# A change to a kernel

A Trainium2 kernel in raw Bass. Each change is traced through the code before it is run; then its result is given, and at the end why.

## The inputs

From the reference program:

~~~python
kernel_name = 'mk_adj_seq_d1_adj_128_027991'
_drawn_inputs = setup_inputs
def setup_inputs(seed: int = 0):
    np.random.seed(seed)
    _w = jnp.asarray
    def _rec_inputs():
        import jax
        import jax.numpy as jnp
        _gk = jax.random.key(seed)
        x = -0.003407 + 1.001 * jax.random.normal(jax.random.fold_in(_gk, 1), (3327, 128), jnp.float32)
        _a = jax.random.bernoulli(jax.random.fold_in(_gk, 2), 0.00120228, (3327, 3327))
        adj = _a.astype(jnp.int32)
        return x, adj
    x, adj = _rec_inputs()
    def _L0_gnn_setup():
        import jax, jax.numpy as jnp
        import numpy as np
        LAYER_IDX = 2
        T = 5
        K = 2
        EXP_DILATION = False
        QUANTILES = (0.25, 0.5, 0.75)
        SELF_RATIO = 0.5
        USE_SELF = True
        RESIDUAL = True
        key = jax.random.key(seed)
        kx, ka, kw = jax.random.split(key, 3)
        N, D = (1024, 128)
        x = jax.random.normal(kx, (N, D), dtype=jnp.float32)
        A = (jax.random.uniform(ka, (N, N)) < 0.05).astype(jnp.int32)
        W = jax.random.normal(kw, (D, D), dtype=jnp.float32) / np.sqrt(D).astype(np.float32)
        b = jnp.zeros((D,), dtype=jnp.float32)
        return {'x': x, 'A': A, 'W': W, 'b': b}
    _L0_gnn_all = _L0_gnn_setup()
    _L0_gnn_in = {k: v for k, v in _L0_gnn_all.items() if k in ('W', 'b', )}
    del _L0_gnn_all
    return {
        "x": x,
        "adj": adj,
        "L0_gnn_W": _L0_gnn_in["W"],
        "L0_gnn_b": _L0_gnn_in["b"],
    }
def setup_inputs(seed=0):
    import zlib
    import numpy as np
    out = dict(_drawn_inputs(seed))
    spreads = {'L0_gnn_b': (0.0, 0.1)}
    factors = {}
    for name, (base, spread) in spreads.items():
        noise = np.random.default_rng([zlib.crc32(name.encode()), seed]).standard_normal(out[name].shape)
        drawn = base * np.exp(spread * noise) if base else spread * noise
        out[name] = jnp.asarray(drawn.astype(out[name].dtype))
    for name, factor in factors.items():
        out[name] = (out[name] * factor).astype(out[name].dtype)
    return out
~~~

## The kernel

This version passes the check below. Parts that the changes do not touch are left out, as marked.

~~~python
from contextlib import ExitStack
import concourse.bass as bass
import numpy as np
from concourse import mybir
F32 = mybir.dt.float32
BF16 = mybir.dt.bfloat16
I32 = mybir.dt.int32
U32 = mybir.dt.uint32
ALU = mybir.AluOpType
ACT = mybir.ActivationFunctionType
AX = mybir.AxisListType
P = 128
GT = 6
RING = 6
BANKS = 3
AHEAD = 1
CHUNK = 3
BITS = 16
TOP = 16
LEVELS = 3
SLOTS = 12
MID = 32
BIG = float(np.finfo(np.float32).max)
NOROW = 8192
THIRD_HALF = float(np.float32(0.5) * np.float32(1.0 / 3.0))
EXPONENT = 0x7F800000
def build(nc, x, adj, W, b, flag_rows, out):
    N, D = x.shape
    assert D == P
    NW = -(-N // BITS)
    assert NW <= 256 and 8 + BITS <= 24
    NP = NW * BITS
    NT = -(-N // P)
    LAST = N - P
    NG = NT // GT
    TT = NT - NG * GT
    assert 0 < TT <= CHUNK and GT % CHUNK == 0 and GT == RING and GT % BANKS == 0 and NG >= 3
    NC = GT // CHUNK
    NF = (LEVELS + 1) * TOP + 3
    SUM = (LEVELS + 1) * TOP
    with ExitStack() as ctx:
        def sb(name, shape, dt):
            return ctx.enter_context(nc.sbuf_tensor(name, shape, dt))
        def psum(name, shape, dt=F32):
            return ctx.enter_context(nc.psum_tensor(name, shape, dt))
        def sem(name):
            return ctx.enter_context(nc.semaphore(name))
# ... lines 48 to 59 left out
        before = sb("before", [P, P], BF16)
# ... lines 61 to 67 left out
        pads = sb("pads", [P, 2, D], F32)
# ... lines 69 to 87 left out
        flags = sb("flags", [P, 3, GT], BF16)
        mid_here = sb("mid_here", [P, 1], F32)
        mid_before = sb("mid_before", [P, 1], BF16)
        place = sb("place", [P, 3, GT], F32)
        hot = sb("hot", [P, 2, GT, P], BF16)
        hot_mid = sb("hot_mid", [P, GT, MID], BF16)
        hotT = sb("hotT", [P, 2, GT * P], F32)
        exponent = sb("exponent", [P, 2, LEVELS * TOP], I32)
        col_base = sb("col_base", [P, 2, TOP], F32)
        cand = sb("cand", [P, 2, LEVELS * TOP], F32)
        cand_rest = sb("cand_rest", [P, LEVELS * TOP], F32)
        top_a = sb("top_a", [P, 8], F32)
        top_b = sb("top_b", [P, TOP], F32)
        gone = sb("gone", [P, 2], F32)
        odd = sb("odd", [P, 1], F32)
        kept = sb("kept", [P, TOP], F32)
        keys = sb("keys", [P, SLOTS], F32)
        keys0 = sb("keys0", [P, SLOTS], F32)
        missing = sb("missing", [P, SLOTS], F32)
        idx = sb("idx", [P, SLOTS], U32)
        idx_tail = sb("idx_tail", [P, SLOTS], U32)
        w_low = sb("w_low", [P, 2, 2], F32)
        ga_all = sb("ga", [P, SLOTS, D], F32)
        ga_tail = sb("ga_tail", [P, SLOTS, D], F32)
        gb = sb("gb", [P, SLOTS, D], F32)
        agg = sb("agg", [P, 2, D], F32)
        combT = sb("combT", [P, CHUNK * P], F32)
        res = sb("res", [P, NC, CHUNK, D], F32)
        mid = sb("mid", [MID, NF], F32)
        mid_exp = sb("mid_exp", [MID, LEVELS * TOP], I32)
# ... lines 118 to 155 left out
        ps_hotT = psum("ps_hotT", [P, 1024], BF16)
        ps_comb = psum("ps_comb", [P, 512])
# ... lines 158 to 173 left out
        s_sq = sem("adj_squared")
# ... lines 175 to 179 left out
        s_comp = sem("blocks_filled")
        s_idx = sem("indices_ready")
        s_pads = sem("pads_written")
        s_go = sem("gathers_issued")
        s_gath = sem("rows_gathered")
        s_gath_tail = sem("tail_rows_gathered")
        s_agg = sem("agg_ready")
        s_hps = sem("hotT_in_psum")
        s_hT = sem("hotT_copied")
        s_cps = sem("comb_in_psum")
        s_comb = sem("comb_copied")
        s_ops = sem("out_in_psum")
        s_res = sem("result_ready")
# ... lines 193 to 218 left out
        def groups(eng, front):
            front(0, GT, 0)
            front(1, GT, 1)
            with eng.Fori(2, NG) as g:
                front(g, GT, 2)
            front(NG, TT, 2)
        @block.sync
        def _(sp):
            def load(g, i, wait):
                if wait:
                    sp.wait_ge(s_sq, g * GT + (i + 1 - RING))
                t = g * GT + i
                src = adj[LAST:N, :] if isinstance(g, int) and t == NT - 1 else adj[bass.ds(t * P, P), :]
                sp.dma_start(adj_ring[i % RING][:, 0:N], src).then_inc(s_adj[i % RING], 16)
            def front(g, tiles, older):
                for i in range(tiles):
                    load(g, i, wait=older > 0)
                    if older == 0 and i == 0:
                        sp.dma_start(w_in[:], W).then_inc(s_wb, 16)
                        sp.dma_start(b_row[:], b.rearrange("(a d) -> a d", a=1)).then_inc(s_wb, 16)
                        sp.dma_start(b_col[:], b.rearrange("(d a) -> d a", a=1)).then_inc(s_wb, 16)
            groups(sp, front)
            sp.wait_ge(s_sln, 1)
            n_slow = sp.value_load(slow_n[0:1, 0:1], min_val=0, max_val=N)
            with sp.If(n_slow > 0):
                sp.dma_start(flag_rows[0:(NT - 1) * P].rearrange("(t p) -> p t", p=P),
                             slow_i[:, 0:NT - 1], allow_slow_non_contiguous=True).then_inc(s_slsc, 16)
                sp.dma_start(flag_rows[(NT - 1) * P:N].rearrange("(p a) -> p a", a=1),
                             slow_i[NT * P - N:P, NT - 1:NT], allow_slow_non_contiguous=True).then_inc(s_slsc, 16)
                sp.wait_ge(s_mwr, 16)
                sp.wait_ge(s_slsc, 32)
                sp.dma_start(slow_row, flag_rows.rearrange("(a n) -> a n", a=1)).then_inc(s_slin, 16)
                sp.dma_start(xT, x.rearrange("n d -> d n"), allow_slow_non_contiguous=True).then_inc(s_slin, 16)
                sp.wait_ge(s_slin, 32)
                with sp.Fori(0, N) as r:
                    is_slow = sp.value_load(slow_row[0:1, bass.ds(r, 1)], min_val=0, max_val=1)
                    with sp.If(is_slow > 0):
                        sp.dma_start(a_row[:, 0:N], adj[bass.ds(r, 1), :].broadcast_to([P, N])).then_inc(s_ra, 16)
                        sp.wait_ge(s_ro, 1)
                        sp.sem_clear(s_ro)
                        sp.dma_start(out[bass.ds(r, 1), :].rearrange("a d -> d a"), out_col[:],
                                     allow_slow_non_contiguous=True).then_inc(s_rw, 16)
                        sp.wait_ge(s_rw, 16)
                        sp.sem_clear(s_rw)
        @block.gpsimd
        def _(pool):
            steps = [0]
            def step(ins):
                steps[0] += 1
                ins.then_inc(s_pool_step, 1)
                pool.wait_ge(s_pool_step, steps[0])
            step(nc.gpsimd.memset(ident[:], 0.0))
            step(nc.gpsimd.affine_select(out=ident[:], in_=ident[:], compare_op=ALU.not_equal, fill=1.0, base=0,
# ... lines 272 to 275 left out
            step(nc.gpsimd.iota(word_no[:], [[1, NW]], base=0, channel_multiplier=0,
                                allow_small_or_imprecise_dtypes=True))
            nc.gpsimd.memset(ones_f[:], 1.0).then_inc(s_const, 1)
            step(nc.gpsimd.iota(dest_no[:], [[1, P]], base=1, channel_multiplier=0,
                                allow_small_or_imprecise_dtypes=True))
# ... lines 281 to 286 left out
            step(nc.gpsimd.iota(row_code[:, :, 1], [[0, NT]], base=0, channel_multiplier=1,
                                allow_small_or_imprecise_dtypes=True))
            step(nc.gpsimd.iota(row_code[:, NT - 1:NT, 1], [[0, 1]], base=LAST % 64, channel_multiplier=1,
                                allow_small_or_imprecise_dtypes=True))
            step(nc.gpsimd.memset(counts_here[:], 1.0))
            step(nc.gpsimd.memset(counts_here[0:NT * P - N, NT - 1:NT], 0.0))
            step(nc.gpsimd.memset(pads[:, 0, :], -BIG))
            step(nc.gpsimd.memset(pads[:, 1, :], BIG))
            step(nc.gpsimd.memset(ga_all[:], 0.0))
            step(nc.gpsimd.memset(ga_tail[:], 0.0))
            step(nc.gpsimd.memset(gb[:], 0.0))
            step(nc.gpsimd.memset(mid_x[:], 0.0))
            step(nc.gpsimd.iota(spread[:], [[16, 2], [1, 16], [0, 8]], base=0, channel_multiplier=-1,
                                allow_small_or_imprecise_dtypes=True))
            nc.gpsimd.iota(part_i[:], [[0, 1]], base=0, channel_multiplier=1).then_inc(s_const, 1)
            def load_x(g):
                pool.dma_start(x_grp[:], x[bass.ds(g * (GT * P), GT * P), :].rearrange("(t p) d -> p t d", p=P)
                               ).then_inc(s_x, 16)
            def back(g, tiles):
                for c in range(-(-tiles // CHUNK)):
                    pool.wait_ge(s_res, g * NC + (c + 1))
                    pool.sem_inc(s_go, 1)
                    n = min(CHUNK, tiles - c * CHUNK)
                    if tiles == GT:
                        rows = out[bass.ds(g * (GT * P) + c * CHUNK * P, n * P), :]
                        pool.dma_start(rows.rearrange("(t p) d -> p t d", p=P), res[:, c, 0:n, :]).then_inc(s_wr, 16)
                    else:
                        first = (NG * GT) * P
                        pool.dma_start(out[first:LAST + 1, :].rearrange("(t p) d -> p t d", p=P),
                                       res[:, 0, 0:TT - 1, :]).then_inc(s_wr, 16)
                        pool.dma_start(out[LAST + 1:LAST + 113, :], res[1:113, 0, TT - 1, :]).then_inc(s_wr, 16)
                        pool.dma_start(out[LAST + 113:N, :], res[113:P, 0, TT - 1, :]).then_inc(s_wr, 16)
            def front(g, tiles, older):
                if older == 2:
                    back(g - 2, GT)
                    load_x(g - 1)
                tail = tiles < GT
                if not tail and older:
                    pool.wait_ge(s_agg, g)
                    pool.sem_inc(s_go, 1)
                nc.gpsimd.tensor_copy((ga_tail if tail else ga_all)[:, SLOTS - 2:SLOTS, :], pads[:]).then_inc(s_pads, 1)
                pool.wait_ge(s_idx, g + 1)
                pool.wait_ge(s_pads, g + 1)
                pool.sem_inc(s_go, 1)
                for s in range(SLOTS):
                    nc.gpsimd.indirect_dma_start(
                        (ga_tail if tail else ga_all)[:, s, :], None, x,
                        bass.IndirectOffsetOnAxis(ap=(idx_tail if tail else idx)[:, s:s + 1], axis=0),
                        bounds_check=N - 1, oob_is_err=False).then_inc(s_gath_tail if tail else s_gath, 16)
            load_x(0)
            pool.dma_start(x_tail[:, 0:TT - 1, :],
                           x[NG * GT * P:(NT - 1) * P, :].rearrange("(t p) d -> p t d", p=P)).then_inc(s_x_tail, 16)
            pool.dma_start(x_tail[:, TT - 1, :], x[LAST:N, :]).then_inc(s_x_tail, 16)
            groups(pool, front)
            pool.wait_ge(s_midx, 1)
            nc.gpsimd.indirect_dma_start(mid_x[:], None, x, bass.IndirectOffsetOnAxis(ap=mid_row[:], axis=0),
                                         bounds_check=N - 1, oob_is_err=False).then_inc(s_mgath, 16)
            pool.wait_ge(s_midx, 2)
            pool.wait_ge(s_mpads, 1)
            for u in range(4):
                nc.gpsimd.indirect_dma_start(mid_g[:, u, :], None, x,
                                             bass.IndirectOffsetOnAxis(ap=mid_idx[:, u:u + 1], axis=0),
                                             bounds_check=N - 1, oob_is_err=False).then_inc(s_mgath, 16)
            back(NG - 1, GT)
            back(NG, TT)
            pool.wait_ge(s_mres, 1)
            pool.wait_ge(s_wr, 16 * (NG * NC + 3))
            nc.gpsimd.indirect_dma_start(out, bass.IndirectOffsetOnAxis(ap=mid_row[:], axis=0), mid_out[:], None,
                                         bounds_check=N - 1, oob_is_err=False).then_inc(s_mwr, 16)
            pool.wait_ge(s_mwr, 16)
        @block.scalar
        def _(act):
            def square(g, i, wait):
                act.wait_ge(s_adj[i % RING], g * 16 + 16)
                if wait:
                    act.wait_ge(s_words, g * GT + (i + 1 - RING))
                else:
                    act.wait_ge(s_vconst, 1)
                nc.scalar.activation(sq_ring[:, i % RING, :], adj_ring[i % RING][:], ACT.Square,
                                     accum_out=row_sum[:, bass.ds(g * GT + i, 1)]).then_inc(s_sq, 1)
            def hot_copy(g, tiles, k):
                act.wait_ge(s_hps, g * 2 + (k + 1))
                if not isinstance(g, int) or g >= 1:
                    act.wait_ge(s_cps, g * NC)
                nc.scalar.activation(hotT[:, k, 0:tiles * P], ps_hotT[:, 0:tiles * P], ACT.Copy).then_inc(s_hT, 1)
            def comb_copy(g, tiles, c):
                n = min(CHUNK, tiles - c * CHUNK) * P
                act.wait_ge(s_cps, g * NC + (c + 1))
                if not (isinstance(g, int) and g == 0 and c == 0):
                    act.wait_ge(s_ops, g * NC + c)
                nc.scalar.activation(combT[:, 0:n], ps_comb[:, 0:n], ACT.Copy).then_inc(s_comb, 1)
            def result_copy(g, tiles, c):
                n = min(CHUNK, tiles - c * CHUNK)
                act.wait_ge(s_ops, g * NC + (c + 1))
                if not isinstance(g, int) or g > 0:
                    act.wait_ge(s_wr, g * (NC * 16))
                nc.scalar.activation(res[:, c, 0:n, :], ps_out[c][:, 0:n * P].rearrange("p (t d) -> p t d", d=D),
                                     ACT.Copy).then_inc(s_res, 1)
            def front(g, tiles, older):
                for i in range(0 if older == 0 else TT, tiles):
                    square(g, i, wait=older > 0)
                    if older == 0 and i == 0:
                        act.wait_ge(s_wps, 1)
                        nc.scalar.activation(wT[:], ps_comb[:, 0:D], ACT.Copy).then_inc(s_wT, 1)
                if tiles == GT:
                    square(g + 1, 0, wait=True)
                if older == 2:
                    comb_copy(g - 2, GT, 0)
                if tiles == GT:
                    for i in range(1, TT):
                        square(g + 1, i, wait=True)
                if older == 2:
                    result_copy(g - 2, GT, 0)
                    comb_copy(g - 2, GT, 1)
                if older:
                    hot_copy(g - 1, GT, 0)
                if older == 2:
                    result_copy(g - 2, GT, 1)
                if older:
                    hot_copy(g - 1, GT, 1)
            groups(act, front)
            for u in range(4):
                last = nc.scalar.activation(mid_g[:, u, :], mid_pads[:], ACT.Copy)
            last.then_inc(s_mpads, 1)
            comb_copy(NG - 1, GT, 0)
            result_copy(NG - 1, GT, 0)
            comb_copy(NG - 1, GT, 1)
            hot_copy(NG, TT, 0)
            result_copy(NG - 1, GT, 1)
            hot_copy(NG, TT, 1)
            comb_copy(NG, TT, 0)
            result_copy(NG, TT, 0)
            act.wait_ge(s_mT, 1)
            for u in range(4):
                h, sh = u // 2, u % 2
                last = nc.scalar.activation(mid_s[:, 0, sh * 8:sh * 8 + 8, h * 16:h * 16 + 16],
# ... lines 423 to 425 left out
        def _(pe):
            pe.wait_ge(s_const, 1)
            pe.wait_ge(s_wb, 48)
            nc.tensor.transpose(ps_comb[:, 0:D], w_in[:], ident[:]).then_inc(s_wps, 1)
            pe.wait_ge(s_vconst, 1)
            def pack(g, i, wait):
                pe.wait_ge(s_sq, g * GT + (i + 1))
                if wait:
                    pe.wait_ge(s_top, g * GT + (i + 1 - BANKS))
                bank = ps_words[i % BANKS][:, 0:NW]
                nc.tensor.matmul(bank, ones_bf[0:1, :], word_no[0:1, :], start=True, stop=False)
                for k in range(BITS):
                    last = nc.tensor.matmul(bank, bit_diag[:, k, :], sq_ring[:, i % RING, k * NW:(k + 1) * NW],
                                            start=False, stop=(k == BITS - 1))
                last.then_inc(s_words, 1)
            def turn_hot(g, tiles, k):
                pe.wait_ge(s_hot, g + 1)
                if not (isinstance(g, int) and g == 0 and k == 0):
                    pe.wait_ge(s_hT, g * 2 + k)
                for i in range(tiles):
                    last = nc.tensor.transpose(ps_hotT[:, i * P:(i + 1) * P], hot[:, k, i, :], ident_bf[:])
                last.then_inc(s_hps, 1)
            def combine(g, tiles, c):
                n = min(CHUNK, tiles - c * CHUNK)
                xs = x_tail if tiles < GT else x_grp
                pe.wait_ge(s_agg, g + 1)
                pe.wait_ge(s_hT, g * 2 + 2)
                if tiles < GT:
                    pe.wait_ge(s_x_tail, 32)
                else:
                    pe.wait_ge(s_x, g * 16 + 16)
                if isinstance(g, int) and g == 0 and c == 0:
                    pe.wait_ge(s_wT, 1)
                else:
                    pe.wait_ge(s_comb, g * NC + c)
                for k in range(2):
                    nc.tensor.matmul(ps_comb[:, 0:n * P], agg[:, k, :], hotT[:, k, c * CHUNK * P:(c * CHUNK + n) * P],
                                     start=(k == 0), stop=False)
                for i in range(n):
                    last = nc.tensor.matmul(ps_comb[:, i * P:(i + 1) * P], xs[:, c * CHUNK + i, :],
                                            half_ident[:], start=False, stop=(i == n - 1))
                last.then_inc(s_cps, 1)
            def project(g, tiles, c):
                n = min(CHUNK, tiles - c * CHUNK)
                xs = x_tail if tiles < GT else x_grp
                if not isinstance(g, int) or g > 0:
                    pe.wait_ge(s_res, g * NC)
                nc.tensor.matmul(ps_out[c][:, 0:n * P], ident[:], xs[:, c * CHUNK:c * CHUNK + n, :].rearrange(
                    "p t d -> p (t d)"), start=True, stop=False)
                pe.wait_ge(s_comb, g * NC + (c + 1))
                for i in range(n):
                    nc.tensor.matmul(ps_out[c][:, i * P:(i + 1) * P], ones_f[0:1, :], b_row[:],
                                     start=False, stop=False)
                    last = nc.tensor.matmul(ps_out[c][:, i * P:(i + 1) * P], combT[:, i * P:(i + 1) * P], wT[:],
                                            start=False, stop=(i == n - 1))
                last.then_inc(s_ops, 1)
            def places(g, tiles):
                pe.wait_ge(s_flags, g + 1)
                nc.tensor.matmul(ps_place[:, :, 0:tiles], before[:], flags[:, :, 0:tiles], start=True, stop=False)
                for d in range(1, tiles):
                    nc.tensor.matmul(ps_place[:, :, d:tiles], ones_bf[:], flags[:, :, 0:tiles - d],
                                     start=False, stop=False)
                for i in range(tiles):
                    last = nc.tensor.matmul(ps_place[:, 2, i:i + 1], ones_bf[:], mid_before[:], start=False,
                                            stop=(i == tiles - 1))
                last.then_inc(s_place, 1)
            def fill_blocks(g, tiles):
                pe.wait_ge(s_hot, g + 1)
                for k in range(2):
                    for i in range(tiles):
                        nc.tensor.matmul(ps_bl[:, k, :], hot[:, k, i, :], high[:, i, 0:SUM + 1],
                                         start=(i == 0), stop=(i == tiles - 1))
                for i in range(tiles):
                    last = nc.tensor.matmul(ps_mid, hot_mid[:, i, :], high[:, i, :], start=(i == 0),
                                            stop=(i == tiles - 1))
                last.then_inc(s_comp, 1)
            def front(g, tiles, older):
                for i in range(0 if older == 0 else AHEAD, tiles):
                    pack(g, i, wait=older > 0 or i >= BANKS)
                places(g, tiles)
                if older == 2:
                    combine(g - 2, GT, 0)
                    project(g - 2, GT, 0)
                if tiles == GT:
                    pack(g + 1, 0, wait=True)
                if older == 2:
                    combine(g - 2, GT, 1)
                if older:
                    turn_hot(g - 1, GT, 0)
                if older == 2:
                    project(g - 2, GT, 1)
                if older:
                    turn_hot(g - 1, GT, 1)
                if tiles == GT:
                    for i in range(1, AHEAD):
                        pack(g + 1, i, wait=True)
                fill_blocks(g, tiles)
            groups(pe, front)
            pe.wait_ge(s_mkeys, 1)
            for h in range(2):
                nc.tensor.matmul(ps_words[0][:, h * TOP:(h + 1) * TOP], spread[:, h, :], mid_top[:],
                                 start=True, stop=True)
            nc.tensor.matmul(ps_words[0][:, 64:64 + MID], ones_f[0:MID, :], mid_ndiag[:], start=True,
                             stop=True).then_inc(s_mspread, 1)
            combine(NG - 1, GT, 0)
            project(NG - 1, GT, 0)
            combine(NG - 1, GT, 1)
            turn_hot(NG, TT, 0)
            project(NG - 1, GT, 1)
            turn_hot(NG, TT, 1)
            combine(NG, TT, 0)
            project(NG, TT, 0)
            pe.wait_ge(s_mgath, 16 * 5)
            pe.wait_ge(s_res, NG * NC)
            for u in range(4):
                last = nc.tensor.transpose(ps_mT[:, u * P:(u + 1) * P], mid_g[:, u, :], ident[:])
            last.then_inc(s_mT, 1)
            nc.tensor.matmul(ps_words[1][:, 0:MID], mid_x[:], half_ident[0:MID, 0:MID], start=True,
                             stop=True).then_inc(s_mxT, 1)
            pe.wait_ge(s_mcomb, 1)
            nc.tensor.matmul(ps_words[2][0:MID, 0:D], mid_t[:, 1, :], wT[:], start=True, stop=False)
            nc.tensor.matmul(ps_words[2][0:MID, 0:D], ones_f[0:1, 0:MID], b_row[:], start=False,
                             stop=True).then_inc(s_mops, 1)
            pe.wait_ge(s_slsum, 1)
            nc.tensor.matmul(ps_small[:, 0:1], ones_f[:], slow_sum[:], start=True, stop=True).then_inc(s_slps, 1)
            pe.wait_ge(s_sln, 1)
            n_slow = pe.value_load(slow_n[0:1, 0:1], min_val=0, max_val=N)
            with pe.If(n_slow > 0):
                pe.wait_ge(s_slin, 32)
                with pe.Fori(0, N) as r:
                    is_slow = pe.value_load(slow_row[0:1, bass.ds(r, 1)], min_val=0, max_val=1)
                    with pe.If(is_slow > 0):
                        pe.wait_ge(s_rc, 1)
                        pe.sem_clear(s_rc)
                        nc.tensor.matmul(ps_out[0][:, 0:1], wT[:], comb_col[:], start=True, stop=True).then_inc(s_rp, 1)
        @block.vector
        def _(dve):
            v = nc.vector
            steps = [0]
            def step(ins):
                steps[0] += 1
                ins.then_inc(s_step, 1)
                dve.wait_ge(s_step, steps[0])
            def restart():
                dve.sem_clear(s_step)
                steps[0] = 0
            def did(ins):
                steps[0] += 1
                ins.then_inc(s_step, 1)
                return steps[0]
            def need(n):
                dve.wait_ge(s_step, n)
            for i in range(RING):
                step(v.memset(adj_ring[i][:, N:NP], 0))
            step(v.memset(mid[:], 0.0))
            step(v.memset(mid_before[:], 0.0))
            step(v.memset(slow[:], 0.0))
            step(v.memset(fields[:], 0.0))
            dve.wait_ge(s_const, 1)
            step(v.tensor_copy(ident_bf[:], ident[:]))
            step(v.tensor_scalar(half_ident[:], ident[:], 0.5, None, ALU.mult))
            for k in range(BITS):
                last = v.tensor_scalar(bit_diag[:, k, :], ident_bf[:], float(2 ** (k + 8)), None, ALU.mult)
            last.then_inc(s_vconst, 1)
            dve.wait_ge(s_const, 2)
# ... lines 591 to 598 left out
            def list_words(g, i):
                dve.wait_ge(s_words, g * GT + (i + 1))
                dve.sem_inc(s_passed, 1)
                bank = ps_words[i % BANKS][:, 0:NW]
                step(v.max(words[:, i, 0:8], bank))
                step(v.match_replace(rest_words[:], words[:, i, 0:8], bank, -1.0))
                v.max(words[:, i, 8:16], rest_words[:]).then_inc(s_top, 1)
            def decode(g, tiles):
                w, lo, rs = words[:, 0:tiles, :], low_i[:, 0:tiles, :], rest[:, 0:tiles, :]
# ... lines 608 to 637 left out
                v.tensor_tensor(flags[:, 2, 0:tiles], li, up, ALU.subtract).then_inc(s_flags, 1)
            def assign(g, tiles):
                dve.wait_ge(s_place, g + 1)
                pl = place[:, :, 0:tiles]
                step(v.scalar_tensor_tensor(out=pl, in0=ps_place[:, :, 0:tiles], scalar=1.0,
                                            in1=flags[:, :, 0:tiles], op0=ALU.add, op1=ALU.mult))
                if not isinstance(g, int) or g > 0:
                    dve.wait_ge(s_hps, g * 2)
                for k in range(2):
                    for i in range(tiles):
                        v.tensor_scalar(hot[:, k, i, :], dest_no[:], place[:, k, i:i + 1], None, ALU.is_equal)
                for i in range(tiles):
                    last = v.tensor_scalar(hot_mid[:, i, :], dest_no[:, 0:MID], place[:, 2, i:i + 1], None,
                                           ALU.is_equal)
                last.then_inc(s_hot, 1)
                here = did(v.tensor_reduce(mid_here[:], flags[:, 2, 0:tiles], AX.X, ALU.add))
                sl = slow[:, bass.ds(g * GT, tiles)]
                step(v.scalar_tensor_tensor(out=sl, in0=place[:, 0, 0:tiles], scalar=float(P), in1=sl,
                                            op0=ALU.is_gt, op1=ALU.max))
                did(v.tensor_tensor(mid_before[:], mid_before[:], mid_here[:], ALU.add))
                step(v.scalar_tensor_tensor(out=sl, in0=place[:, 1, 0:tiles], scalar=float(P), in1=sl,
                                            op0=ALU.is_gt, op1=ALU.max))
                step(v.scalar_tensor_tensor(out=sl, in0=place[:, 2, 0:tiles], scalar=float(MID), in1=sl,
                                            op0=ALU.is_gt, op1=ALU.max))
            def columns(ex, base, cd, hb, number):
                did(v.tensor_scalar(ex, hb.bitcast(I32), 23, None, ALU.logical_shift_right))
                step(v.tensor_scalar(base, number, float(1 - NW * (127 + 8)), None, ALU.add))
                return did(v.scalar_tensor_tensor(
                    out=cd.rearrange("p (l t) -> p l t", t=TOP), in0=ex.rearrange("p (l t) -> p l t", t=TOP),
                    scalar=float(NW), in1=base.unsqueeze(1).broadcast_to([base.shape[0], LEVELS, TOP]),
                    op0=ALU.mult, op1=ALU.add))
            def block_indices(g, tail):
                dve.wait_ge(s_comp, g + 1)
                out_idx = idx_tail if tail else idx
                wl = w_low[:, int(tail), :]
                n = ps_bl[:, 1, SUM:SUM + 1]
                did(v.tensor_tensor(mid[:], mid[:], ps_mid, ALU.add))
                columns(exponent[:, 1, :], col_base[:, 1, :], cand[:, 1, :], ps_bl[:, 1, 0:LEVELS * TOP],
                        ps_bl[:, 1, LEVELS * TOP:SUM])
                both = columns(exponent[:, 0, :], col_base[:, 0, :], cand[:, 0, :], ps_bl[:, 0, 0:LEVELS * TOP],
                               ps_bl[:, 0, LEVELS * TOP:SUM])
                b8 = did(v.max(top_b[:, 0:8], cand[:, 1, :]))
                g0 = did(v.tensor_scalar(gone[:, 0:1], n, 8.0, 3.0, ALU.is_ge, ALU.add))
                need(b8)
                b_rest = did(v.match_replace(cand_rest[:], top_b[:, 0:8], cand[:, 1, :], -1e6))
                need(g0)
                g1 = did(v.scalar_tensor_tensor(out=gone[:, 1:2], in0=n, scalar=10.0, in1=gone[:, 0:1], op0=ALU.is_ge,
                                                op1=ALU.add))
                need(b_rest)
                b16 = did(v.max(top_b[:, 8:16], cand_rest[:]))
                need(both)
                a8 = did(v.max(top_a[:], cand[:, 0, :]))
                need(max(b16, g1))
                kp = did(v.scalar_tensor_tensor(out=kept[:], in0=slot_no[:], scalar=gone[:, 1:2], in1=top_b[:],
                                                op0=ALU.not_equal, op1=ALU.mult))
                od = did(v.scalar_tensor_tensor(out=odd[:], in0=gone[:, 1:2], scalar=-2.0, in1=n, op0=ALU.mult,
                                                op1=ALU.add))
                need(a8)
                ky = did(v.tensor_copy(keys[:, 0:4].rearrange("p (a c) -> p a c", a=2),
                                  top_a[:, 1:7].rearrange("p (a c) -> p a c", a=2)[:, :, 0:2]))
                need(max(kp, od))
                k0 = did(v.tensor_scalar(kept[:, 0:1], kept[:, 0:1], odd[:, 0:1], None, ALU.mult))
                did(v.tensor_scalar(wl[:, 0:1], n, 9.0, THIRD_HALF, ALU.is_ge, ALU.mult))
                need(k0)
                k8 = did(v.max(keys[:, 4:12], kept[:]))
                did(v.tensor_scalar(wl[:, 1:2], n, 9.0, THIRD_HALF, ALU.is_lt, ALU.mult))
                need(k8)
                step(v.tensor_scalar(keys0[:], keys[:], 0.0, -1.0, ALU.max, ALU.add))
                step(v.tensor_scalar(missing[:], keys[:], 0.0, float(NOROW + 1), ALU.is_le, ALU.mult))
                if not tail and (not isinstance(g, int) or g > 0):
                    dve.wait_ge(s_gath, g * (SLOTS * 16))
                v.tensor_tensor(out_idx[:], keys0[:], missing[:], ALU.add).then_inc(s_idx, 1)
            def low_high(dst_lo, dst_hi, a, c):
                if dst_lo is not None:
                    did(v.tensor_tensor(dst_lo, a, c, ALU.min))
                if dst_hi is not None:
                    did(v.tensor_tensor(dst_hi, a, c, ALU.max))
            def layer_done():
                dve.wait_ge(s_step, steps[0])
            def sort_and_pool(g, tail):
                if tail:
                    dve.wait_ge(s_gath_tail, SLOTS * 16)
                else:
                    dve.wait_ge(s_gath, g * (SLOTS * 16) + SLOTS * 16)
                ga = ga_tail if tail else ga_all
                wl = w_low[:, int(tail), :]
                pa = ga[:].rearrange("p (a c) d -> p a c d", c=2)
                pb = gb[:].rearrange("p (a c) d -> p a c d", c=2)
                low_high(pb[:, :, 0, :], pb[:, :, 1, :], pa[:, :, 0, :], pa[:, :, 1, :])
                layer_done()
                qa = ga[:].rearrange("p (q h c) d -> p q h (c d)", q=3, h=2)
                qb = gb[:].rearrange("p (q h c) d -> p q h (c d)", q=3, h=2)
                low_high(qa[:, :, 0, :], qa[:, :, 1, :], qb[:, :, 0, :], qb[:, :, 1, :])
                layer_done()
                la = ga[:].rearrange("p (q l) d -> p q l d", q=3)
                lb = gb[:].rearrange("p (q l) d -> p q l d", q=3)
                low_high(lb[:, :, 1, :], lb[:, :, 2, :], la[:, :, 1, :], la[:, :, 2, :])
                layer_done()
                A, B = ga[:, 4:12, :], gb[:, 4:12, :]
                low_high(None, B[:, 4, :], A[:, 0, :], A[:, 4, :])
                low_high(B[:, 3, :], None, A[:, 3, :], A[:, 7, :])
                low_high(A[:, 1:3, :], A[:, 5:7, :], B[:, 1:3, :], B[:, 5:7, :])
                layer_done()
                low_high(B[:, 2, :], A[:, 4, :], A[:, 2, :], B[:, 4, :])
                low_high(A[:, 3, :], B[:, 5, :], B[:, 3, :], A[:, 5, :])
                layer_done()
                low_high(B[:, 1, :], A[:, 2, :], A[:, 1, :], B[:, 2, :])
                low_high(B[:, 3, :], None, A[:, 3, :], A[:, 4, :])
                low_high(A[:, 5, :], None, B[:, 5, :], A[:, 6, :])
                layer_done()
                if not isinstance(g, int) or g > 0:
                    dve.wait_ge(s_cps, g * NC)
                a0, a1 = agg[:, 0, :], agg[:, 1, :]
                w = THIRD_HALF
                step(v.tensor_scalar(a0, ga[:, 0, :], w, None, ALU.mult))
                step(v.tensor_scalar(a1, B[:, 1, :], wl[:, 0:1], None, ALU.mult))
                step(v.scalar_tensor_tensor(out=a0, in0=gb[:, 1, :], scalar=w, in1=a0, op0=ALU.mult, op1=ALU.add))
                step(v.scalar_tensor_tensor(out=a1, in0=A[:, 2, :], scalar=wl[:, 1:2], in1=a1,
                                            op0=ALU.mult, op1=ALU.add))
                step(v.scalar_tensor_tensor(out=a0, in0=gb[:, 2, :], scalar=w, in1=a0, op0=ALU.mult, op1=ALU.add))
                step(v.scalar_tensor_tensor(out=a1, in0=B[:, 3, :], scalar=w, in1=a1, op0=ALU.mult, op1=ALU.add))
                v.scalar_tensor_tensor(out=a1, in0=A[:, 5, :], scalar=w, in1=a1, op0=ALU.mult,
                                       op1=ALU.add).then_inc(s_agg, 1)
            def front(g, tiles, older):
                restart()
                for i in range(tiles):
                    list_words(g, i)
                decode(g, tiles)
                if older and tiles == GT:
                    sort_and_pool(g - 1, False)
                assign(g, tiles)
                block_indices(g, tiles < GT)
            groups(dve, front)
            n = mid[:, SUM:SUM + 1]
            columns(mid_exp[:], mid_base[:], mid_cand[:], mid[:, 0:LEVELS * TOP], mid[:, LEVELS * TOP:SUM])
            layer_done()
            step(v.max(mid_list[:, 0:8], mid_cand[:]))
            step(v.match_replace(mid_crest[:], mid_list[:, 0:8], mid_cand[:], -1e6))
            step(v.max(mid_list[:, 8:16], mid_crest[:]))
# ... lines 777 to 801 left out
            step(last)
            step(v.tensor_reduce(mid_idxf[:], mid_sel[:], AX.X, ALU.add))
            v.tensor_copy(mid_idx[:], mid_idxf[:]).then_inc(s_midx, 1)
            n_all = ps_words[0][:, 64:64 + MID]
            for q, (edge, op) in enumerate(((13.0, ALU.is_ge), (13.0, ALU.is_lt), (15.0, ALU.is_lt), (15.0, ALU.is_ge))):
                step(v.tensor_scalar(mid_w[:, q, :], n_all, edge, THIRD_HALF, op, ALU.mult))
            sort_and_pool(NG - 1, False)
            sort_and_pool(NG, True)
            dve.wait_ge(s_mS, 1)
            home = [0]
            def lines(buf, start, groups_, gstep, run):
                a = mid_s[:, buf, :, :]
                if groups_ == 1:
                    return a[:, start:start + run, :]
                if run == 1:
                    return a[:, start:start + (groups_ - 1) * gstep + 1:gstep, :]
                end = start + groups_ * gstep
                if end <= TOP:
                    return a[:, start:end, :].rearrange("p (g r) m -> p g r m", g=groups_)[:, :, 0:run, :]
                lead = gstep - run
                return a[:, start - lead:start + (groups_ - 1) * gstep + run, :].rearrange(
                    "p (g r) m -> p g r m", g=groups_)[:, :, lead:gstep, :]
            def layer(pairs, copies):
                src, dst = home[0], 1 - home[0]
                for lo, hi, g_, st, run in pairs:
                    low_high(lines(dst, lo, g_, st, run), lines(dst, hi, g_, st, run),
                             lines(src, lo, g_, st, run), lines(src, hi, g_, st, run))
                for at, g_, st, run in copies:
                    v.tensor_copy(lines(dst, at, g_, st, run), lines(src, at, g_, st, run)).then_inc(s_step, 1)
                    steps[0] += 1
                layer_done()
                home[0] = dst
# ... lines 834 to 922 left out
_INS = ["x", "adj", "L0_gnn_W", "L0_gnn_b"]
def kernel(**inputs):
# ... lines 925 to 928 left out
    for name in _INS:
        a = np.ascontiguousarray(inputs[name])
        arrays[f"in_{name}"] = a
        args.append(nc.dram_tensor(f"in_{name}", a.shape, mybir.dt.from_np(a.dtype), kind="ExternalInput").ap())
    rows, feats = arrays["in_x"].shape
    args.append(nc.dram_tensor("flag_rows", (rows,), I32, kind="Internal").ap())
    args.append(nc.dram_tensor("out_0", (rows, feats), F32, kind="ExternalOutput").ap())
# ... lines 936 to 939 left out
~~~

## The check

Each version is built for the chip and then run in the instruction-level simulator with its race detector on. The run must end, and the outputs must be finite and agree with the reference within bounds. A version can fail by a data race, a semaphore race, a deadlock, NaN or inf, wrong values, a read of memory that it has not written, or a refusal by the build. The simulator fills memory that was never written with NaN and refuses most reads of bytes that still belong to an earlier tile. The race detector takes semaphore waits and drains, with what follows from them, as order. Queue order serves between TensorE's matmuls and transposes, except in the row-tile case below; on another engine it does not order a compute instruction's write after an earlier compute instruction's read, whatever the distance. It also counts as data races, when nothing orders them, two engines on one PSUM bank and 32-partition quadrant, reads included; two matmuls from different row tiles of one tiling mode into one bank and quadrant; and two Pool instructions in which different Q7 cores both read or both write the same 16 partitions, the cores being counted from each operand's start partition. A wait on an engine's compute instruction covers its earlier compute instructions. Most reads of SBUF or PSUM bytes last written under another tensor's name are refused, padding included.

## Change 1, to the kernel above

~~~diff
--- before.py
+++ after.py
@@ -13,7 +13,7 @@
 GT = 6
 RING = 6
 BANKS = 3
-AHEAD = 1
+IN_FLIGHT = 3
 CHUNK = 3
 BITS = 16
 TOP = 16
@@ -91,7 +91,7 @@
         place = sb("place", [P, 3, GT], F32)
         hot = sb("hot", [P, 2, GT, P], BF16)
         hot_mid = sb("hot_mid", [P, GT, MID], BF16)
-        hotT = sb("hotT", [P, 2, GT * P], F32)
+        hotT = sb("hotT", [P, 2, 2, GT * P], F32)
         exponent = sb("exponent", [P, 2, LEVELS * TOP], I32)
         col_base = sb("col_base", [P, 2, TOP], F32)
         cand = sb("cand", [P, 2, LEVELS * TOP], F32)
@@ -106,9 +106,11 @@
         missing = sb("missing", [P, SLOTS], F32)
         idx = sb("idx", [P, SLOTS], U32)
         idx_tail = sb("idx_tail", [P, SLOTS], U32)
-        w_low = sb("w_low", [P, 2, 2], F32)
-        ga_all = sb("ga", [P, SLOTS, D], F32)
-        ga_tail = sb("ga_tail", [P, SLOTS, D], F32)
+        w_new = sb("w_new", [P, 2], F32)
+        w_low = sb("w_low", [P, 2], F32)
+        gathered = sb("gathered", [P, SLOTS, D], F32)
+        gathered_tail = sb("gathered_tail", [P, SLOTS, D], F32)
+        ga = sb("ga", [P, SLOTS, D], F32)
         gb = sb("gb", [P, SLOTS, D], F32)
         agg = sb("agg", [P, 2, D], F32)
         combT = sb("combT", [P, CHUNK * P], F32)
@@ -183,6 +185,7 @@
         s_go = sem("gathers_issued")
         s_gath = sem("rows_gathered")
         s_gath_tail = sem("tail_rows_gathered")
+        s_first = sem("slots_read")
         s_agg = sem("agg_ready")
         s_hps = sem("hotT_in_psum")
         s_hT = sem("hotT_copied")
@@ -225,8 +228,8 @@
         @block.sync
         def _(sp):
             def load(g, i, wait):
-                if wait:
-                    sp.wait_ge(s_sq, g * GT + (i + 1 - RING))
+                if wait or i >= IN_FLIGHT:
+                    sp.wait_ge(s_sq, g * GT + (i + 1 - IN_FLIGHT))
                 t = g * GT + i
                 src = adj[LAST:N, :] if isinstance(g, int) and t == NT - 1 else adj[bass.ds(t * P, P), :]
                 sp.dma_start(adj_ring[i % RING][:, 0:N], src).then_inc(s_adj[i % RING], 16)
@@ -292,9 +295,9 @@
             step(nc.gpsimd.memset(counts_here[0:NT * P - N, NT - 1:NT], 0.0))
             step(nc.gpsimd.memset(pads[:, 0, :], -BIG))
             step(nc.gpsimd.memset(pads[:, 1, :], BIG))
-            step(nc.gpsimd.memset(ga_all[:], 0.0))
-            step(nc.gpsimd.memset(ga_tail[:], 0.0))
-            step(nc.gpsimd.memset(gb[:], 0.0))
+            for slots in (gathered, gathered_tail):
+                step(nc.gpsimd.memset(slots[:], 0.0))
+                step(nc.gpsimd.tensor_copy(slots[:, SLOTS - 2:SLOTS, :], pads[:]))
             step(nc.gpsimd.memset(mid_x[:], 0.0))
             step(nc.gpsimd.iota(spread[:], [[16, 2], [1, 16], [0, 8]], base=0, channel_multiplier=-1,
                                 allow_small_or_imprecise_dtypes=True))
@@ -317,22 +320,23 @@
                         pool.dma_start(out[LAST + 1:LAST + 113, :], res[1:113, 0, TT - 1, :]).then_inc(s_wr, 16)
                         pool.dma_start(out[LAST + 113:N, :], res[113:P, 0, TT - 1, :]).then_inc(s_wr, 16)
             def front(g, tiles, older):
+                tail = tiles < GT
+                slots, indices, landed = (gathered_tail, idx_tail, s_gath_tail) if tail else (gathered, idx, s_gath)
+                if older and not tail:
+                    pool.wait_ge(s_first, g)
+                    pool.sem_inc(s_go, 1)
+                    nc.gpsimd.tensor_copy(slots[:, SLOTS - 2:SLOTS, :], pads[:]).then_inc(s_pads, 1)
+                    pool.wait_ge(s_pads, g)
+                pool.wait_ge(s_idx, g + 1)
+                pool.sem_inc(s_go, 1)
+                for s in range(SLOTS):
+                    nc.gpsimd.indirect_dma_start(
+                        slots[:, s, :], None, x,
+                        bass.IndirectOffsetOnAxis(ap=indices[:, s:s + 1], axis=0),
+                        bounds_check=N - 1, oob_is_err=False).then_inc(landed, 16)
                 if older == 2:
                     back(g - 2, GT)
                     load_x(g - 1)
-                tail = tiles < GT
-                if not tail and older:
-                    pool.wait_ge(s_agg, g)
-                    pool.sem_inc(s_go, 1)
-                nc.gpsimd.tensor_copy((ga_tail if tail else ga_all)[:, SLOTS - 2:SLOTS, :], pads[:]).then_inc(s_pads, 1)
-                pool.wait_ge(s_idx, g + 1)
-                pool.wait_ge(s_pads, g + 1)
-                pool.sem_inc(s_go, 1)
-                for s in range(SLOTS):
-                    nc.gpsimd.indirect_dma_start(
-                        (ga_tail if tail else ga_all)[:, s, :], None, x,
-                        bass.IndirectOffsetOnAxis(ap=(idx_tail if tail else idx)[:, s:s + 1], axis=0),
-                        bounds_check=N - 1, oob_is_err=False).then_inc(s_gath_tail if tail else s_gath, 16)
             load_x(0)
             pool.dma_start(x_tail[:, 0:TT - 1, :],
                            x[NG * GT * P:(NT - 1) * P, :].rearrange("(t p) d -> p t d", p=P)).then_inc(s_x_tail, 16)
@@ -366,9 +370,10 @@
                                      accum_out=row_sum[:, bass.ds(g * GT + i, 1)]).then_inc(s_sq, 1)
             def hot_copy(g, tiles, k):
                 act.wait_ge(s_hps, g * 2 + (k + 1))
-                if not isinstance(g, int) or g >= 1:
-                    act.wait_ge(s_cps, g * NC)
-                nc.scalar.activation(hotT[:, k, 0:tiles * P], ps_hotT[:, 0:tiles * P], ACT.Copy).then_inc(s_hT, 1)
+                if not isinstance(g, int) or g >= 2:
+                    act.wait_ge(s_cps, g * NC - NC)
+                nc.scalar.activation(hotT[:, bass.ds(g % 2, 1), k, 0:tiles * P].rearrange("p o n -> p (o n)"),
+                                     ps_hotT[:, 0:tiles * P], ACT.Copy).then_inc(s_hT, 1)
             def comb_copy(g, tiles, c):
                 n = min(CHUNK, tiles - c * CHUNK) * P
                 act.wait_ge(s_cps, g * NC + (c + 1))
@@ -389,21 +394,16 @@
                         act.wait_ge(s_wps, 1)
                         nc.scalar.activation(wT[:], ps_comb[:, 0:D], ACT.Copy).then_inc(s_wT, 1)
                 if tiles == GT:
-                    square(g + 1, 0, wait=True)
+                    for i in range(TT):
+                        square(g + 1, i, wait=True)
                 if older == 2:
                     comb_copy(g - 2, GT, 0)
-                if tiles == GT:
-                    for i in range(1, TT):
-                        square(g + 1, i, wait=True)
-                if older == 2:
                     result_copy(g - 2, GT, 0)
                     comb_copy(g - 2, GT, 1)
-                if older:
-                    hot_copy(g - 1, GT, 0)
+                hot_copy(g, tiles, 0)
                 if older == 2:
                     result_copy(g - 2, GT, 1)
-                if older:
-                    hot_copy(g - 1, GT, 1)
+                hot_copy(g, tiles, 1)
             groups(act, front)
             for u in range(4):
                 last = nc.scalar.activation(mid_g[:, u, :], mid_pads[:], ACT.Copy)
@@ -411,9 +411,7 @@
             comb_copy(NG - 1, GT, 0)
             result_copy(NG - 1, GT, 0)
             comb_copy(NG - 1, GT, 1)
-            hot_copy(NG, TT, 0)
             result_copy(NG - 1, GT, 1)
-            hot_copy(NG, TT, 1)
             comb_copy(NG, TT, 0)
             result_copy(NG, TT, 0)
             act.wait_ge(s_mT, 1)
@@ -459,7 +457,8 @@
                 else:
                     pe.wait_ge(s_comb, g * NC + c)
                 for k in range(2):
-                    nc.tensor.matmul(ps_comb[:, 0:n * P], agg[:, k, :], hotT[:, k, c * CHUNK * P:(c * CHUNK + n) * P],
+                    part = hotT[:, bass.ds(g % 2, 1), k, c * CHUNK * P:(c * CHUNK + n) * P]
+                    nc.tensor.matmul(ps_comb[:, 0:n * P], agg[:, k, :], part.rearrange("p o n -> p (o n)"),
                                      start=(k == 0), stop=False)
                 for i in range(n):
                     last = nc.tensor.matmul(ps_comb[:, i * P:(i + 1) * P], xs[:, c * CHUNK + i, :],
@@ -500,26 +499,23 @@
                                             stop=(i == tiles - 1))
                 last.then_inc(s_comp, 1)
             def front(g, tiles, older):
-                for i in range(0 if older == 0 else AHEAD, tiles):
+                for i in range(0 if older == 0 else TT, tiles):
                     pack(g, i, wait=older > 0 or i >= BANKS)
                 places(g, tiles)
+                if tiles == GT:
+                    pack(g + 1, 0, wait=True)
+                fill_blocks(g, tiles)
+                if tiles == GT:
+                    for i in range(1, TT):
+                        pack(g + 1, i, wait=True)
                 if older == 2:
                     combine(g - 2, GT, 0)
                     project(g - 2, GT, 0)
-                if tiles == GT:
-                    pack(g + 1, 0, wait=True)
-                if older == 2:
                     combine(g - 2, GT, 1)
-                if older:
-                    turn_hot(g - 1, GT, 0)
+                turn_hot(g, tiles, 0)
                 if older == 2:
                     project(g - 2, GT, 1)
-                if older:
-                    turn_hot(g - 1, GT, 1)
-                if tiles == GT:
-                    for i in range(1, AHEAD):
-                        pack(g + 1, i, wait=True)
-                fill_blocks(g, tiles)
+                turn_hot(g, tiles, 1)
             groups(pe, front)
             pe.wait_ge(s_mkeys, 1)
             for h in range(2):
@@ -530,9 +526,7 @@
             combine(NG - 1, GT, 0)
             project(NG - 1, GT, 0)
             combine(NG - 1, GT, 1)
-            turn_hot(NG, TT, 0)
             project(NG - 1, GT, 1)
-            turn_hot(NG, TT, 1)
             combine(NG, TT, 0)
             project(NG, TT, 0)
             pe.wait_ge(s_mgath, 16 * 5)
@@ -581,6 +575,7 @@
             step(v.memset(mid_before[:], 0.0))
             step(v.memset(slow[:], 0.0))
             step(v.memset(fields[:], 0.0))
+            step(v.memset(w_new[:], 0.0))
             dve.wait_ge(s_const, 1)
             step(v.tensor_copy(ident_bf[:], ident[:]))
             step(v.tensor_scalar(half_ident[:], ident[:], 0.5, None, ALU.mult))
@@ -669,8 +664,9 @@
             def block_indices(g, tail):
                 dve.wait_ge(s_comp, g + 1)
                 out_idx = idx_tail if tail else idx
-                wl = w_low[:, int(tail), :]
+                wl = w_new
                 n = ps_bl[:, 1, SUM:SUM + 1]
+                old = did(v.tensor_copy(w_low[:], w_new[:]))
                 did(v.tensor_tensor(mid[:], mid[:], ps_mid, ALU.add))
                 columns(exponent[:, 1, :], col_base[:, 1, :], cand[:, 1, :], ps_bl[:, 1, 0:LEVELS * TOP],
                         ps_bl[:, 1, LEVELS * TOP:SUM])
@@ -714,17 +710,17 @@
                     did(v.tensor_tensor(dst_hi, a, c, ALU.max))
             def layer_done():
                 dve.wait_ge(s_step, steps[0])
-            def sort_and_pool(g, tail):
+            def first_layer(g, tail):
                 if tail:
                     dve.wait_ge(s_gath_tail, SLOTS * 16)
                 else:
                     dve.wait_ge(s_gath, g * (SLOTS * 16) + SLOTS * 16)
-                ga = ga_tail if tail else ga_all
-                wl = w_low[:, int(tail), :]
-                pa = ga[:].rearrange("p (a c) d -> p a c d", c=2)
+                pa = (gathered_tail if tail else gathered)[:].rearrange("p (a c) d -> p a c d", c=2)
                 pb = gb[:].rearrange("p (a c) d -> p a c d", c=2)
-                low_high(pb[:, :, 0, :], pb[:, :, 1, :], pa[:, :, 0, :], pa[:, :, 1, :])
-                layer_done()
+                did(v.tensor_tensor(pb[:, :, 0, :], pa[:, :, 0, :], pa[:, :, 1, :], ALU.min))
+                step(v.tensor_tensor(pb[:, :, 1, :], pa[:, :, 0, :], pa[:, :, 1, :], ALU.max))
+                dve.sem_inc(s_first, 1)
+            def sort_and_pool(g, wl):
                 qa = ga[:].rearrange("p (q h c) d -> p q h (c d)", q=3, h=2)
                 qb = gb[:].rearrange("p (q h c) d -> p q h (c d)", q=3, h=2)
                 low_high(qa[:, :, 0, :], qa[:, :, 1, :], qb[:, :, 0, :], qb[:, :, 1, :])
@@ -763,10 +759,12 @@
                 for i in range(tiles):
                     list_words(g, i)
                 decode(g, tiles)
+                assign(g, tiles)
                 if older and tiles == GT:
-                    sort_and_pool(g - 1, False)
-                assign(g, tiles)
+                    first_layer(g - 1, False)
                 block_indices(g, tiles < GT)
+                if older and tiles == GT:
+                    sort_and_pool(g - 1, w_low)
             groups(dve, front)
             n = mid[:, SUM:SUM + 1]
             columns(mid_exp[:], mid_base[:], mid_cand[:], mid[:, 0:LEVELS * TOP], mid[:, LEVELS * TOP:SUM])
@@ -805,8 +803,10 @@
             n_all = ps_words[0][:, 64:64 + MID]
             for q, (edge, op) in enumerate(((13.0, ALU.is_ge), (13.0, ALU.is_lt), (15.0, ALU.is_lt), (15.0, ALU.is_ge))):
                 step(v.tensor_scalar(mid_w[:, q, :], n_all, edge, THIRD_HALF, op, ALU.mult))
-            sort_and_pool(NG - 1, False)
-            sort_and_pool(NG, True)
+            first_layer(NG - 1, False)
+            sort_and_pool(NG - 1, w_low)
+            first_layer(NG, True)
+            sort_and_pool(NG, w_new)
             dve.wait_ge(s_mS, 1)
             home = [0]
             def lines(buf, start, groups_, gstep, run):
~~~

### Trace

1. Hunks in order.
   - `AHEAD` becomes `IN_FLIGHT = 3`.
   - `hotT` gains a parity dimension, from 6144 to 12288 B per partition.
   - `w_low` is split into `w_new` and `w_low`; `gathered`, `gathered_tail` and a private `ga` replace `ga_all`/`ga_tail`. New semaphore `s_first`.
   - SP `load` waits on `s_sq` at depth 3.
   - Pool start: pads go into both gather buffers; the `gb` memset is removed.
   - Pool `front`: gathers come before `back`/`load_x`, gated by `s_first` instead of `s_agg`.
   - ACT: `hot_copy` writes slot `g % 2`, waits one group less on `s_cps`, and runs in its own group; two squares run ahead.
   - PE: `combine` reads slot `g % 2`; `front` is reordered; two packs run ahead; the tail `turn_hot` calls move.
   - DVE: `w_new` memset, a copy into `w_low`, `first_layer` split from `sort_and_pool`, new order.

2. Numbers: N=3327, NT=26, NG=4, TT=2, NC=2, NW=208, NP=3328. Fronts are g=0, g=1, a runtime loop over g=2 and 3, then g=4 with 2 tiles.

3. SP. For tile t the wait is `s_sq >= t-2`: tile 3 waits 1, tile 6 waits 4, tile 25 waits 23. Slot t%6 needs square t-6, that is `s_sq >= t-5`, which is weaker. Square t-3 needs only earlier loads. Closed.

4. Squares and packs. ACT front 0 does tiles 0 to 7; squares 6 and 7 wait `s_words >= 1` and `2`. PE front 0 packs 0 to 5, then 6 after `places`, then 7 after `fill_blocks`. Pack 7 waits `s_top >= 5`, met by DVE listing group 0. Front 1 starts both at i=2 (tile 8). Front 3 covers 24 and 25, and front 4 has `range(2, 2)`, empty on both. Each tile is packed once, in bank t%3.

5. Could front 0 deadlock? PE: `places(0)`, pack 6, `fill_blocks(0)` on `s_hot>=1`, pack 7, `turn_hot(0,0)`, `turn_hot(0,1)` on `s_hT>=1`. ACT, after square 7, does `hot_copy(0,0)` on `s_hps>=1`, then `hot_copy(0,1)` on 2. DVE: `assign(0)` on `s_place`, then `block_indices(0)` on `s_comp>=1`. These are acyclic. In front 1, `assign(1)` waits `s_hps >= 2`, produced entirely in front 0.

6. Front 2 on three engines. PE, after fill and pack 19: `combine(0,0)`, `project(0,0)`, `combine(0,1)`, `turn_hot(2,0)`, `project(0,1)`, `turn_hot(2,1)`. ACT: comb 0, result 0, comb 1, hot 0, result 1, hot 1. `combine(0,0)` needs `s_agg>=1` (DVE front 1), `s_hT>=2` (front 0) and `s_x>=16`. `combine(0,1)` needs `s_comb>=1`; `comb_copy(0,1)` needs `s_ops>=1`; `hot_copy(2,0)` needs `s_hps>=5` and `s_cps>=2`, both earlier on PE. DVE reaches `sort_and_pool(1)` on `s_cps>=2` only after `block_indices(2)`, while PE's combine(0) needs no later DVE work. No cycle.

7. Front 3 and the end. `combine(1)` takes `s_agg>=2` from DVE front 2; `hot_copy(3,·)` needs `s_cps>=4`. In front 4, `combine(2)` takes `s_agg>=3`, and `hot_copy(4,·)` needs `s_hps>=9`, `10` and `s_cps>=6`, which combine(2) supplies first. Afterwards combine(3) needs `s_agg>=4` and `s_hT>=8`; combine(4) needs `s_hT>=10`, complete in front 4. The removed tail calls are thus accounted for.

8. Is a `hotT` slot overwritten while read? `hot_copy(g)` writes slot g%2, last read by combine(g-2). The total of `s_cps` after group g-2 is 2(g-1), exactly `g * NC - NC`. For g=0 and 1 the slots are fresh. Tail columns 0:256 of slot 0 are written before combine(4). The views are `[P,1,n]` merged to `[P,n]`, in SBUF, legal for ACT output and matmul input; a runtime `g % 2` is an ordinary loop expression.

9. PSUM. `turn_hot(g)` and combine may now overlap `block_indices(g)`, which reads `ps_bl` and `ps_mid`. `ps_hotT` is 1024 x 2 B and `ps_comb` 512 x 4 B, each a full 2 KiB bank, so neither shares with `ps_bl`. The declarations of `ps_out` and `ps_bl` are left out; result width 384 fp32 leaves each `ps_out[c]` 1536 B. The Trainium skill forbids two engines on one bank and quadrant at once. combine/project formerly overlapped DVE's `ps_place` reads. `ps_bl` is rewritten only after `s_hot` of the next group, later on DVE than `block_indices(g)`. PE runs transposes in queue order, and k=1 waits `s_hT >= 2g+1` before reusing `ps_hotT`.

10. `hot` and `high`. `assign(g+1)` waits `s_hps >= 2g+2`, after both `fill_blocks(g)` and the transposes on PE. `high` is rewritten in decode (partly left out) only after `block_indices(g)` has waited on `s_comp`.

11. Gather buffer. `first_layer(g-1)` waits all g*192 of `s_gath`, issues min and max, waits on the max's `s_step`, then increments `s_first`. Pool at g waits `s_first >= g`, copies pads, waits `s_pads >= g` (one per full group from g=1: 1, 2, 3), then `s_idx >= g+1`, then gathers. The engine increment is waited before the sequencer increment, so the reads are complete. The next gathers' increments cannot help an earlier wait, since they follow it.

12. Initialization. Both gather buffers are zeroed and padded with waits; skipped out-of-range indices keep zeros, old finite rows or pads. `gb` lost its memset: `pb[:, :, 0]` and `[1]` write all 12 slots first. `ga`: `qa` writes q=3, h=2, c=2, all 12 slots, before `la` reads. `w_new` is zeroed before the first copy. No unwritten read.

13. Weights. `block_indices(g)` copies group g-1's weights to `w_low` and then writes `w_new`; `sort_and_pool(g-1, w_low)` follows. At the end `w_low` holds group 3 and `w_new` group 4. The later `need` values exceed `old`, so the overwrite follows the copy. The last `w_low` reader is stepped before the next copy.

14. Does `gb` or `ga` race between groups? The final `sort_and_pool` instruction reads `A[:, 5, :]` with only `s_agg`. The next `ga` write comes after a step on a later DVE instruction (`first_layer` or `list_words`), which covers it. `restart` finds every `s_step` increment waited.

15. `x_grp`: `load_x(g-1)` follows `back(g-2)`, which waited `s_res` for c=1, so project(g-2,1) is over. Four loads give `s_x` 64 for combine(3). Moving gathers first only releases DVE earlier.

16. Space. Growth is about 12 KiB. The rings take 79872+39936 B, the four slot buffers 24576, `hotT` 12288; with a rough allowance for the other tensors the sum is put near 185 KiB, below the 208 KiB usable that the Trainium skill gives on its SBUF page. Other declarations are left out, so the total is not exact.

17. Forecast: the riskiest new access is the early overwrite of `gathered`, closed by `pool.wait_ge(s_first, g)`; second is the `hotT` slot, closed by `g * NC - NC`. No fault is met; the remaining doubt is the runtime modulo and the unseen declarations.

Verdict before the run: it passes the check (chance of passing: 83 in 100).

### Result

The version passed the check.

## Why change 1 passed

A near version deadlocked:

~~~text
DeadlockException: Deadlock detected!
simulate(): machine quiescent with 12 timeline(s) still parked — deadlock:
  Core 0: ACT waits for PE, PE waits for ACT.
  The program has branches, so an instruction said to be still to come may never run.
  Core 0: ACT is stuck at I-637 (EventSemaphore, just before kernel.py:382): comb_in_psum (Sem130) is 0 and must be >= 1. PE I-1311 (Matmult, kernel.py:467) would add 1, but comes 28 instructions after I-1260, where PE is stuck; 6 more instructions would add to it.
[cut]
~~~

From that version to this one:

~~~diff
--- before.py
+++ after.py
@@ -395,11 +395,8 @@
                         nc.scalar.activation(wT[:], ps_comb[:, 0:D], ACT.Copy).then_inc(s_wT, 1)
                 if tiles == GT:
-                    square(g + 1, 0, wait=True)
+                    for i in range(TT):
+                        square(g + 1, i, wait=True)
                 if older == 2:
                     comb_copy(g - 2, GT, 0)
-                if tiles == GT:
-                    for i in range(1, TT):
-                        square(g + 1, i, wait=True)
-                if older == 2:
                     result_copy(g - 2, GT, 0)
                     comb_copy(g - 2, GT, 1)
~~~

The place most likely to break is front 2, where PE now does `pack(g + 1, i, wait=True)` for tile 19 before `combine(g - 2, GT, 0)`. That pack waits `pe.wait_ge(s_sq, g * GT + (i + 1))`, which is 20, so ACT must issue square 19 before it waits for the combine. The line `for i in range(TT):` ahead of `comb_copy(g - 2, GT, 0)` does so. Square 19 itself needs `s_words >= 14`, already given by packs in PE's earlier work.

The near version kept only square 18 before `comb_copy` and put square 19 after it. ACT then waited for combine(0,0), which stood behind pack 19 on PE, which waited for ACT's square 19. The message fits: ACT parks on `comb_in_psum` 0, needing 1, and PE's add lies 28 instructions past I-1260. The part of the message shown does not name the wait at I-1260, but the printed code does: the 17 matmuls of pack 19, the 5 of combine(0,0) and the waits among them come to about 28, and the `s_sq` wait of pack 19 is the only wait on ACT that far ahead.

The deciding rule comes from code and message: each engine's stream stops at an unmet wait, so the two orders must not cross. The other new access, overwriting `gathered`, is held by `pool.wait_ge(s_first, g)`.

On a chip. No chip run of this version is shown, and a pass in the simulator leaves that open.

The trace in hindsight. Step 6 decided it: it ordered front 2 and found no cycle. It began PE after pack 19 and ACT after the squares, so it never wrote down that pack 19 needs square 19 ahead of `comb_copy`, the dependence the near version broke; step 4 gave the tile counts and waits of front 0, not this one. Step 1 lists "two squares run ahead" as if new; two ran ahead before as well, and what changed on ACT is that both now stand ahead of `comb_copy`. Step 3's "Square t-3 needs only earlier loads" leaves out the square's `s_words` wait and the copies ahead of it on ACT. The last sentence of step 15 is false: "Moving gathers first only releases DVE earlier". The move also puts `back` and `load_x` behind `pool.wait_ge(s_idx, g + 1)`; this is harmless because `fill_blocks(g)` precedes `combine(g-2)` on PE. Step 16's "near 185 KiB" and ring bytes rest on left-out declarations; step 9 left the placement of `ps_out` and `ps_bl` open, step 10 rests on `decode`. The pass settles the build, the modulo and bank doubts for the check.

To carry over. When work for the next group is pulled ahead on two engines' queues, check that the producer engine issues it before any wait on a result that the consumer engine yields only after using it.
